# A change to a kernel

A Trainium2 kernel in Tile. Each change is traced through the code before it is run; then its result is given, and at the end why.

## The inputs

From the reference program:

~~~python
kernel_name = 'mk_conv_attn_hybrid_d2_conv_nchw256_68f6f3'
~~~

The reference program's inputs, by name, type and shape:

~~~text
x: float32 [2, 256, 64, 64]
L0_conv_W_in: float32 [256, 512]
L0_conv_conv_w: float32 [256, 4]
L0_conv_conv_b: float32 [256]
L0_conv_W_x: float32 [256, 48]
L0_conv_W_dt: float32 [16, 256]
L0_conv_b_dt: float32 [256]
L0_conv_A_log: float32 [256, 16]
L0_conv_D: float32 [256]
L0_conv_W_out: float32 [256, 256]
L1_attn_ln_gamma: float32 [256]
L1_attn_ln_beta: float32 [256]
L1_attn_f_in_proj_w: float32 [1024, 256]
L1_attn_f_conv_w: float32 [512, 1, 4]
L1_attn_f_conv_b: float32 [512]
L1_attn_f_x_proj_w: float32 [48, 512]
L1_attn_f_dt_proj_w: float32 [512, 16]
L1_attn_f_dt_proj_b: float32 [512]
L1_attn_f_A_log: float32 [512, 16]
L1_attn_f_D: float32 [512]
L1_attn_f_out_proj_w: float32 [256, 512]
L1_attn_b_in_proj_w: float32 [1024, 256]
L1_attn_b_conv_w: float32 [512, 1, 4]
L1_attn_b_conv_b: float32 [512]
L1_attn_b_x_proj_w: float32 [48, 512]
L1_attn_b_dt_proj_w: float32 [512, 16]
L1_attn_b_dt_proj_b: float32 [512]
L1_attn_b_A_log: float32 [512, 16]
L1_attn_b_D: float32 [512]
L1_attn_b_out_proj_w: float32 [256, 512]
L1_ffn_Wr: float32 [256, 8]
L1_ffn_br: float32 [8]
L1_ffn_W1: float32 [8, 256, 256]
L1_ffn_b1: float32 [8, 256]
L1_ffn_g1: float32 [8, 256]
L1_ffn_be1: float32 [8, 256]
L1_ffn_m1: float32 [8, 256]
L1_ffn_v1: float32 [8, 256]
L1_ffn_W2: float32 [8, 256, 256]
L1_ffn_b2: float32 [8, 256]
L1_ffn_g2: float32 [8, 256]
L1_ffn_be2: float32 [8, 256]
L1_ffn_m2: float32 [8, 256]
L1_ffn_v2: float32 [8, 256]
L1_ffn_Wo: float32 [8, 256, 256]
L1_ffn_bo: float32 [8, 256]
~~~

## The kernel

This version passes the check below. Parts that the changes do not touch are left out, as marked.

~~~python
from contextlib import ExitStack
import concourse.bass as bass
import concourse.tile as tile
from concourse import mybir
from concourse.masks import make_identity
from concourse._compat import with_exitstack
F32 = mybir.dt.float32
AF = mybir.ActivationFunctionType
ALU = mybir.AluOpType
AX = mybir.AxisListType
P = 128
NB, C, L = 2, 256, 4096
KC = C // P
T = 512
NCH = L // T
NS = 16
DTR = 16
XC = 64
QN = 8
SG = 4
CG = P // SG
POOL_C = (0, 2, 5)
POOL_HALF = (4, 0)
SUMS = {(0, 0): (-1,), (2, 0): (0, 1), (4, 0): (2, 3), (6, 0): (4,), (7, 0): (5, 6)}
POOL_AT = {0: "b3", 1: "c0 b4", 2: "b5", 3: "c2 b6", 4: "b7", 5: "h4 b8", 6: "c5 b9", 7: "b10"}
HUGE = 1e37
TILES = [(r, col, (col - r) % 2) for r, col in ((0, 0), (1, 1), (0, 1), (1, 0))]
SLOTS = {
    2: dict(xs=(-23, -22), conv=(-20,), dbc=-16, dt=(-14, -13), z=(-10, -9), out=(7, 8)),
    4: dict(
        xs=(-31, -30, -24, -23), conv=(-26, -21), dbc=-17, dt=(-15, -13, -11, -9), z=(-6, -5, -3, -2),
# ... lines 32 to 37 stand in the diff
ACT_ROOM, ACT_BEHIND = 2.6, 1.2
V_CW, V_CB, V_DB, V_D, V_A = 0, 4, 5, 6, 7
NV = V_A + NS
M_B, M_G, M_BE, M_M, M_V = range(5)
class Scan:
    def __init__(self, params, din, batch, layer, flip):
        self.params, self.din, self.nj = params, din, din // P
        self.batch, self.layer, self.flip = batch, layer, flip
    def cols(self, c):
        c = NCH - 1 - c if self.flip else c
        return slice(c * T, (c + 1) * T)
class Slots:
    QUEUES = ("sp", "pe", "act", "dve0", "dve", "pool", "pe2")
    def __init__(self):
        self.at = {}
        self.products, self.acts, self.banks = {}, {}, []
    def count(self, slot, products=0, acts=0, banks=()):
        self.products[slot] = self.products.get(slot, 0) + products
        self.acts[slot + 1] = self.acts.get(slot + 1, 0) + acts
        self.banks.extend((slot, slot + n, 1) for n in banks)
    def put(self, slot, queue, fn):
        self.at.setdefault((slot, queue), []).append(fn)
# ... lines 60 to 63 left out
        for slot in range(first, end):
# ... lines 65 to 67 left out
def hybrid_kernel(ctx: ExitStack, tc: tile.TileContext, a: dict, out: bass.AP):
    nc = tc.nc
    PSUM = bass.MemoryType.PSUM
    DRAM = bass.MemoryType.DRAM
    const = ctx.enter_context(tc.tile_pool(name="const", bufs=1))
    drp = ctx.enter_context(tc.tile_pool(name="drp", bufs=1, space=DRAM))
    ident = const.tile([P, P], F32, name="ident")
    make_identity(nc, ident)
    columns = const.tile([P, 6], F32, name="columns")
    one_col, eps3, eps5, eps10, huge, mean_col = (columns[:, k : k + 1] for k in range(6))
    for column, value in (
        (one_col, 1.0), (eps3, 1e-3), (eps5, 1e-5), (eps10, 1e-10), (huge, HUGE), (mean_col, 1.0 / C),
# ... lines 80 to 95 left out
    t_dram = [drp.tile([P, KC, L], F32, name=f"t_dram{b}") for b in range(NB)]
    n2_dram = [drp.tile([P, NCH, KC, T], F32, name=f"n2_dram{b}") for b in range(NB)]
    nf_dram = [drp.tile([P, NCH, KC, T], F32, name=f"nf_dram{b}") for b in range(NB)]
    sc = const.tile([P, 2, E, KC], F32, name="sc")
    of = const.tile([P, 2, E, KC], F32, name="of")
    wr = const.tile([P, KC, E], F32, name="wr")
    br = const.tile([P, E], F32, name="br")
    early, u_dram, featured = {}, {}, set()
    def rsqrt(dst, src, eps, scale=1.0):
        nc.scalar.activation(dst, src, AF.Ln, bias=eps, scale=scale)
        nc.scalar.activation(dst, dst, AF.Exp, scale=-0.5)
    def over_channels(t):
        return t.rearrange("p (o t) -> p o t", o=1).to_broadcast([P, KC, T])
    with ExitStack() as st:
        wp = st.enter_context(tc.tile_pool(name="wp", bufs=1))
        wk = st.enter_context(tc.tile_pool(name="wk", bufs=1))
        bcp = st.enter_context(tc.tile_pool(name="bcp", bufs=4))
        bcd = st.enter_context(tc.tile_pool(name="bcd", bufs=2, space=DRAM))
        bqp = st.enter_context(tc.tile_pool(name="bqp", bufs=6))
        ps_y = st.enter_context(tc.tile_pool(name="ps_y", bufs=1, space=PSUM))
        ps_d = st.enter_context(tc.tile_pool(name="ps_d", bufs=2, space=PSUM))
        psp = st.enter_context(tc.tile_pool(name="psp", bufs=3, space=PSUM))
        lngb = const.tile([P, 2, KC], F32, name="lngb")
        nc.sync.dma_start(lngb, a["ln_gb"])
        one_row = const.tile([P, 1], F32, name="one_row")
        nc.sync.dma_start(one_row, a["one_row"])
        stack = const.tile([P, CG], F32, name="stack")
        nc.vector.tensor_reduce(
            stack, ident.rearrange("p (c s) -> p c s", s=SG), AX.X, ALU.add
        )
        half = const.tile([P, P // 2], F32, name="half")
        nc.vector.tensor_reduce(half, ident.rearrange("p (s c) -> p c s", s=2), AX.X, ALU.add)
        nc.vector.tensor_scalar(half, half, 0.5, None, ALU.mult)
        sl = Slots()
# ... lines 130 to 151 stand in the diff
                w["out"] = wp.tile([P, nj, C], F32, tag="w_out", name=f"w_out_{tag}")
                nc.sync.dma_start(w["out"], job.params["W_out"].rearrange("(j p) n -> p j n", p=P))
            def small():
# ... lines 155 to 160 stand in the diff
                    nc.scalar.mul(
                        w["conv"][:, j, k, :], half, w["vec"][:, j, V_CW + k : V_CW + k + 1]
                    )
            def diagonal(j):
                if j == 0:
                    job.diagonal = wp.tile([P, nj, P], F32, tag="w_d", name=f"w_d_{tag}")
                nc.scalar.mul(
                    job.diagonal[:, j, :].rearrange("p (q c) -> p q c", q=SG),
                    ident.rearrange("p (c q) -> p q c", q=SG), w["vec"][:, j, V_D : V_D + 1],
                )
# ... lines 171 to 188 stand in the diff
            return st6
        def group_norm(st6, jobs_of, tag):
            mv = wk.tile([P, KC, 2], F32, tag="mv", name=f"mv_{tag}")
            for k in range(KC):
                nc.vector.bn_aggr(mv[:, k, :], st6[:, k, :, :].rearrange("p c s -> p (c s)"))
            mean, var = mv[:, :, 0], mv[:, :, 1]
            g16 = wk.tile([P, T], F32, tag="th", name=f"g16_{tag}", bufs=3)
            g16, blk8 = g16[:, : P // 8], g16[:, P : 2 * P]
            nc.vector.tensor_reduce(g16, ident.rearrange("p (g k) -> p g k", k=8), AX.X, ALU.add)
            nc.vector.tensor_scalar(
                blk8.rearrange("p (g k) -> p g k", k=8),
                g16.rearrange("p (g o) -> p g o", o=1).to_broadcast([P, P // 8, 8]),
                1.0 / 8, None, ALU.mult,
            )
            ps = psp.tile([P, T], F32, tag="ps", name=f"gm_{tag}")
            nc.tensor.matmul(ps[:, :KC], blk8, mean, start=True, stop=True)
            dm = wk.tile([P, KC], F32, tag="dm", name=f"dm_{tag}")
            nc.vector.tensor_tensor(dm, mean, ps[:, :KC], ALU.subtract)
            nc.vector.tensor_tensor(dm, dm, dm, ALU.mult)
            nc.vector.tensor_tensor(dm, dm, var, ALU.add)
            nc.tensor.matmul(ps[:, KC : 2 * KC], blk8, dm, start=True, stop=True)
            gs = wp.tile([P, KC], F32, tag="gn_s", name=f"gn_s_{tag}", bufs=2)
            rsqrt(gs, ps[:, KC : 2 * KC], eps5)
            gb = wp.tile([P, KC], F32, tag="gn_b", name=f"gn_b_{tag}", bufs=2)
            nc.vector.scalar_tensor_tensor(gb, ps[:, :KC], -1.0, gs, ALU.mult, ALU.mult)
            jobs_of.gs, jobs_of.gb = gs, gb
        l0 = dict(W_in=a["l0_W_in"], W_x=a["l0_W_x"], W_dt=a["l0_W_dt"], W_out=a["l0_W_out"], vec=a["l0_vec"], bias=a["l0_bias"])
        lf, lb = (
            {k: a[f"{d}_{k}"] for k in ("W_in", "W_x", "W_dt", "W_out", "vec", "bias")} for d in "fb"
        )
        kinds = [(l0, 256, 0, False), (lf, 512, 1, False), (lb, 512, 1, True)]
        jobs = [Scan(p, d, b, layer, flip) for b in range(NB) for p, d, layer, flip in kinds]
        steps = [(job, c) for job in jobs for c in range(NCH)]
        starts = [sum(8 * job.nj for job, _ in steps[:i]) for i in range(len(steps) + 1)]
        cks = [{} for _ in steps]
        tags = [f"{n}_{c}" for n in range(len(jobs)) for c in range(NCH)]
        def norm(i):
# ... lines 226 to 231 stand in the diff
                def load():
                    alloc()
                    nc.sync.dma_start(ck["nx"], n2_dram[b][:, NCH - 1 - c, :, :])
                sl.put(s0 - 44, "sp", load)
                return
            def load_x():
                ck["x"] = wk.tile([P, KC, T], F32, tag="x", name=f"x_{tag}")
                src = t_dram[b] if job.layer else a["x"][b].rearrange("(k p) l -> p k l", p=P)
                nc.sync.dma_start(ck["x"], src[:, :, s])
            if job.layer == 0:
                def scale():
                    alloc()
                    for k in range(KC):
                        nc.scalar.activation(
                            ck["nx"][:, k, :], ck["x"][:, k, :], AF.Identity,
                            bias=job.gb[:, k : k + 1], scale=job.gs[:, k : k + 1],
                        )
                sl.put(s0 - 32, "sp", load_x)
                sl.put(s0 - 25, "act", scale)
                return
            def mean():
                ck["ps"] = psp.tile([P, T], F32, tag="ps", name=f"mean_{tag}")
# ... lines 254 to 257 left out
            def centre():
                ck["cen"] = wk.tile([P, KC, T], F32, tag="cen", name=f"cen_{tag}")
                nc.vector.tensor_tensor(ck["cen"], ck["x"], over_channels(ck["ps"]), ALU.subtract)
            def square():
                alloc()
                nc.scalar.activation(ck["nx"], ck["cen"], AF.Square)
            def variance():
                ck["var"] = psp.tile([P, T], F32, tag="ps", name=f"var_{tag}")
                for k in range(KC):
                    nc.tensor.matmul(
                        ck["var"], mean_w, ck["nx"][:, k, :], start=(k == 0), stop=(k == KC - 1)
                    )
            def roots():
                ck["r1"] = psp.tile([P, T], F32, tag="ps", name=f"r1_{tag}")
                rsqrt(ck["r1"], ck["var"], eps5)
                rsqrt(ck["var"], ck["var"], eps10, scale=1.0 + 1e-5)
            def divide():
                nc.vector.tensor_tensor(ck["nx"], ck["cen"], over_channels(ck["r1"]), ALU.mult)
                nc.vector.tensor_tensor(ck["cen"], ck["cen"], over_channels(ck["var"]), ALU.mult)
            def add():
                nc.gpsimd.tensor_tensor(ck["x"], ck["x"], ck["nx"], ALU.add)
            def affine():
                for k in range(KC):
                    nc.scalar.activation(
                        ck["nx"][:, k, :], ck["cen"][:, k, :], AF.Identity,
                        bias=lngb[:, 1, k : k + 1], scale=lngb[:, 0, k : k + 1],
                    )
            def store():
                nc.sync.dma_start(n2_dram[b][:, c, :, :], ck["nx"])
                nc.sync.dma_start(t_dram[b][:, :, s], ck["x"])
            for d, queue, fn in (
                (-48, "sp", load_x), (-44, "pe", mean), (-43, "dve", centre), (-42, "act", square),
                (-41, "pe", variance), (-40, "act", roots), (-39, "dve", divide), (-39, "pool", add),
                (-35 if c else -38, "act", affine), (-34, "sp", store),
            ):
                sl.put(s0 + d + (6 if c == 0 else 0), queue, fn)
            s0 += 6 if c == 0 else 0
            sl.count(s0 - 44, 2, 0, (1,))
            sl.count(s0 - 43, 0, 1)
            sl.count(s0 - 41, 2, 4, (2,))
            sl.count(s0 - 40, 0, 0, (1,))
            sl.count(s0 - (36 if c else 39), 0, 2.3)
        def in_proj(job, ck, half, j, name):
            ps = psp.tile([P, T], F32, tag="ps", name=name)
# ... lines 302 to 314 stand in the diff
                    ps[0] = in_proj(job, ck, 0, j, f"xs_{tag}_{j}")
                def act():
                    pair = slice(j // 2 * 2, j // 2 * 2 + 2)
                    if j % 2 == 0:
                        ck["xs", j // 2] = wk.tile([P, 2, T + 3], F32, tag="xs", name=f"xs_{tag}_{j}")
                        nc.scalar.copy(ck["xs", j // 2][:, :, 0:3], job.kept[:, pair, :])
                    nc.scalar.copy(ck["xs", j // 2][:, j % 2, 3:], ps[0])
                    if j % 2:
                        nc.scalar.copy(job.kept[:, pair, :], ck["xs", j // 2][:, :, T:])
                return (0, "pe", pe), (1, "act", act)
            def conv(jp):
                v, th = {}, {}
                def pe():
                    for r in range(2):
                        v[r] = psp.tile([P, T], F32, tag="ps", name=f"conv_{tag}_{jp}{r}")
                    for k in range(5):
# ... lines 331 to 337 stand in the diff
                def act(r):
                    j = 2 * jp + r
                    th[r] = wk.tile([P, T], F32, tag="th", name=f"thx_{tag}_{j}", bufs=3)
# ... lines 341 to 349 stand in the diff
                    (2, "dve0", lambda: dve(0)), (3, "dve0", lambda: dve(1)),
                )
            def x_proj():
                v = {}
                def pe():
# ... lines 355 to 366 stand in the diff
                return (0, "pe", pe), (1, "act", act)
            def softplus(j):
                v = {}
# ... lines 370 to 376 stand in the diff
                    nc.scalar.activation(v["dt"], v["ps"], AF.Abs)
                    nc.scalar.activation(v["dt"], v["dt"], AF.Exp, scale=-1.0)
                    nc.scalar.activation(v["dt"], v["dt"], AF.Ln, bias=one_col)
                def dve():
                    nc.vector.scalar_tensor_tensor(v["dt"], v["ps"], 0.0, v["dt"], ALU.max, ALU.add)
                def pool():
# ... lines 383 to 390 stand in the diff
                    (0, "pe", pe), (1, "act", act), (2, "dve", dve), (2, "pool", pool),
                    (3, "sp", lambda: store("dt")), (4, "sp", lambda: store("xdt")),
                )
            def gate(j):
                v = {}
                def pe():
                    v["ps"] = in_proj(job, ck, 1, j, f"z_{tag}_{j}")
                def act():
# ... lines 399 to 407 stand in the diff
                for d, queue, fn in work:
# ... lines 409 to 415 stand in the diff
                put(at["dt"][j], softplus(j))
                sl.count(s0 + at["dt"][j], 1, 3, (2,))
                sl.count(s0 + at["z"][j], 2, 1, (2,))
            for jp in range(nj // 2):
                put(at["conv"][jp], conv(jp))
                sl.count(s0 + at["conv"][jp], 5, 1, (1, 2))
# ... lines 422 to 428 stand in the diff
        quads = [
            (i, jp, n) for i, (job, _) in enumerate(steps) for jp in range(job.nj // 2) for n in range(QN)
        ]
        nq = len(quads)
        bq, da, y = {}, {}, {}
        pending, wanted = [], []
        def at(g):
            i, jp, n = quads[g]
            return i, 2 * jp + n // SG, n % SG
        def load_states(i, h, sg):
            t = bcp.tile([P, T], F32, tag=f"bc{h}", name=f"bc{h}_{tags[i]}_{sg}", bufs=4)
            src = cks[i]["bc"][h, sg * SG : (sg + 1) * SG, :]
# ... lines 441 to 443 left out
            cks[i]["bc", h, sg] = t
        def load_rep(i, key, j):
            t = wk.tile([P, SG, T], F32, tag=f"r{key}", name=f"r{key}_{tags[i]}_{j}", bufs=2)
            src = cks[i]["rep", key, j].rearrange("(c o q) t -> c o (q t)", o=1, q=SG)
# ... lines 448 to 450 left out
            cks[i]["r" + key, j] = t
            if key == "dt":
# ... lines 453 to 457 left out
        def emit_cut(i, j):
            t, job = cks[i]["rdt", j], steps[i][0]
            a0 = cks[i]["a0", j] = wk.tile([P, 2, SG], F32, tag="a0", name=f"a0_{tags[i]}_{j}", bufs=2)
            for k in range(2):
                q = 2 * k + 1
                nc.scalar.activation(
                    a0[:, k, :], job.w["a"][:, j, q * SG : (q + 1) * SG], AF.Exp, scale=t[:, q, 0:1]
                )
            nc.scalar.activation(t[:, 1::2, 0], t[:, 1::2, 0], AF.Identity, scale=0.0, bias=huge)
        def load_later(i):
            for sg, (b, c) in enumerate(((-12, -6), (-10, -2), (-8, -2), (-6, 0))):
                pending.append((starts[i] + b, ("bc",), lambda sg=sg: load_states(i, 0, sg), i))
                pending.append((starts[i] + c, ("bc",), lambda sg=sg: load_states(i, 1, sg), i))
            for j in range(steps[i][0].nj):
                for key, off in (("xdt", (-10, -12)[j % 2]), ("dt", -9)):
                    pending.append(
                        (starts[i] + 8 * j + off, ("rep", key, j), lambda j=j, key=key: load_rep(i, key, j), i)
                    )
            pending.sort(key=lambda p: p[0])
# ... lines 477 to 481 left out
        def want_b(*gs):
            wanted.extend(g for g in gs if g < nq)
            while wanted:
                i, j, sg = at(wanted[0])
                if ("bc", 0, sg) not in cks[i] or ("rxdt", j) not in cks[i]:
# ... lines 487 to 490 left out
        def emit_b(g):
# ... lines 492 to 494 left out
            nc.gpsimd.tensor_tensor(bq[g], ck["rxdt", j], over_groups(ck["bc", 0, sg]), ALU.mult)
        def emit_decay(g, h):
# ... lines 497 to 500 left out
            da[g, h] = ps_d.tile([P, 2, T], F32, tag="da", name=f"da_{g}_{h}")
            for k in range(2):
                q = 2 * h + k
                nc.scalar.activation(
                    da[g, h][:, k, :], cks[i]["rdt", j][:, q, :], AF.Exp,
                    scale=steps[i][0].w["a"][:, j, q * SG + sg : q * SG + sg + 1],
                )
        def emit_join(g, h):
# ... lines 509 to 511 left out
            if c:
                nc.scalar.activation(
                    bq[g][:, q, 0:1], job.h[:, j, sg, q : q + 1], AF.Identity,
                    scale=cks[i]["a0", j][:, h, sg : sg + 1], bias=bq[g][:, q, 0:1],
# ... lines 516 to 519 left out
        def emit_scan(g, h):
# ... lines 521 to 524 left out
            nc.vector.tensor_tensor_scan(
                b if on_pool(g, h) else d, d, b,
                job.h[:, j, sg, 2 * h : 2 * h + 1] if c else 0.0, ALU.mult, ALU.add,
            )
        def emit_times_c(g, h):
            i, j, sg = at(g)
            d, two = da[g, h], slice(2 * h, 2 * h + 2)
            nc.vector.tensor_tensor(
                bq[g][:, two, :], d,
                cks[i]["bc", 1, sg].rearrange("p (o t) -> p o t", o=1).to_broadcast([P, 2, T]), ALU.mult,
            )
        def emit_carry(g, h):
            i, j, sg = at(g)
            d, two = da.pop((g, h)), slice(2 * h, 2 * h + 2)
            if not on_pool(g, h):
                nc.scalar.copy(steps[i][0].h[:, j, sg, two], d[:, :, T - 1])
        def emit_times_c_quad(g, groups=SG):
# ... lines 542 to 544 left out
            nc.gpsimd.tensor_tensor(
                b, b,
                cks[i]["bc", 1, sg].rearrange("p (o t) -> p o t", o=1).to_broadcast([P, groups, T]), ALU.mult,
# ... lines 548 to 555 left out
        def emit_skip(i, j):
            y[i, j] = ps_y.tile([P, T], F32, tag="y", name=f"y_{i}_{j}")
            nc.tensor.matmul(
                y[i, j], steps[i][0].diagonal[:, j, :], cks[i]["xc", j], start=True, stop=False
            )
        def emit_gate(i, j):
            sz = cks[i]["sz", j]
# ... lines 563 to 574 left out
                v[m] = psp.tile([P, T], F32, tag="ps", name=f"o_{tag}_{m}")
# ... lines 576 to 593 left out
        def features(b, c, v, s0):
            featured.add((b, c))
            def mean():
                v["ps"] = psp.tile([P, T], F32, tag="ps", name=f"fmean_{b}{c}")
# ... lines 598 to 608 left out
            def variance():
# ... lines 610 to 614 left out
            def divide():
# ... lines 616 to 626 left out
        def scales():
# ... lines 628 to 636 left out
            def shift():
                bn = v["bn"]
                nc.vector.tensor_tensor(sc, sc, bn[:, :, M_G], ALU.mult)
                nc.vector.tensor_tensor(of, bn[:, :, M_B], bn[:, :, M_M], ALU.subtract)
                nc.vector.tensor_tensor(of, of, sc, ALU.mult)
                nc.vector.tensor_tensor(of, of, bn[:, :, M_BE], ALU.add)
                nc.vector.tensor_scalar(wr, wr, 1.0 / NB, None, ALU.mult)
            sl.put(s0 - 17, "sp", load)
            sl.put(s0 - 12, "act", lambda: rsqrt(sc, v["bn"][:, :, M_V], eps3))
            sl.put(s0 - 11, "dve", shift)
        def experts():
            last = 2 * nq + 15
            banks = sorted(sl.banks, key=lambda r: r[0])
# ... lines 650 to 656 left out
            def sums_in(slot):
                n, h = divmod(slot % 16, 2)
                return 1.25 * len(SUMS.get((n, h), ())) + (1 if (n, h) in ((2, 0), (6, 0)) else 0)
# ... lines 660 to 662 left out
            def follows(l):
# ... lines 664 to 669 left out
                elif k:
# ... lines 671 to 673 left out
                if any(n >= len(times[w]) for w, n, _ in waits):
                    return None
                return max([todo[k][0] + 3] + [times[w][n] + d for w, n, d in waits])
            for slot in range(last):
                behind = max(0.0, behind) + sl.products.get(slot, 0) + sums_in(slot) - PE_ROOM
                act_behind = max(0.0, act_behind) + sl.acts.get(slot + 1, 0) - ACT_ROOM
                for l in (2, 1, 1, 0, 0):
                    at = follows(l)
                    if at is None or slot < at:
# ... lines 683 to 694 left out
        def emit_experts(put):
            ew, before = {}, {}
            def layer(x, dst, l, m, e, key):
                def pe():
                    ps = key["ps", l, m] = psp.tile([P, T], F32, tag="ps", name=f"e{l}{m}_{key['tag']}")
                    for k in range(KC):
                        nc.tensor.matmul(
                            ps, ew[l][:, k, m * P : (m + 1) * P], key[x][:, k, :],
                            start=(k == 0), stop=(k == KC - 1),
                        )
                def act():
                    if dst not in key:
                        key[dst] = wk.tile([P, KC, T], F32, tag=f"e{dst}", name=f"e{dst}_{key['tag']}")
                    if l == 2:
                        nc.scalar.copy(key[dst][:, m, :], key["ps", l, m])
                    else:
                        nc.scalar.activation(
                            key[dst][:, m, :], key["ps", l, m], AF.Relu,
                            bias=of[:, l, e, m : m + 1], scale=sc[:, l, e, m : m + 1],
                        )
                return pe, act
            def load_w(l, e, tag):
                ew[l] = wk.tile([P, KC, C], F32, tag=f"ew{l}", name=f"ew{l}_{tag}")
                nc.sync.dma_start(ew[l], a[("W1", "W2", "Wo")[l]][e].rearrange("(k p) n -> p k n", p=P))
            n = {}
            def load_n(b, c):
                n[b, c] = wk.tile([P, KC, T], F32, tag="en", name=f"en_{b}{c}")
                nc.sync.dma_start(n[b, c], nf_dram[b][:, c, :, :])
            def store(b, c, e, key, by):
                u = u_dram[b, c, e] = drp.tile([P, KC, T], F32, name=f"u_{b}{c}{e}")
                by.dma_start(u, key["u"])
            for b, c, e, times in put:
                key = {"tag": f"{b}{c}_{e}"}
                early[b, c] = e + 1
                if e == 0:
                    at = max(before.get(0, 0) + 3, min(r[0] for r in ready if r[1:] == (b, c)))
                    sl.put(at, "sp", lambda b=b, c=c: load_n(b, c))
                sl.put(times[0], "pe2", lambda b=b, c=c, key=key: key.update(n=n[b, c]))
                for l, (x, dst) in enumerate((("n", "h1"), ("h1", "h2"), ("h2", "u"))):
                    at = before.get(l, times[0] - 6) + 3
                    sl.put(at, "sp", lambda l=l, e=e, key=key: load_w(l, e, key["tag"]))
                    for m in range(KC):
                        slot = before[l] = times[l * KC + m]
                        pe, act = layer(x, dst, l, m, e, key)
# ... lines 739 to 741 left out
                queue = "pool" if times[-1] + 3 > 2 * nq - 8 else "sp"
                sl.put(times[-1] + 3, queue, lambda b=b, c=c, e=e, key=key, by=by: store(b, c, e, key, by))
        ready = []
        st6 = stats_of(0)
        for q in range(4):
# ... lines 747 to 749 left out
            )
            for k in range(KC):
                for h in range(2):
                    nc.vector.bn_stats(st6[:, k, 2 * q + h, :], t[:, k, h, :])
        group_norm(st6, jobs[0], "0")
        for i in range(len(steps)):
            norm(i)
            prepare(i)
            load_later(i)
            finish(i)
        scales()
        experts()
        st6 = stats_of(1)
# ... lines 763 to 769 stand in the diff
            def stat():
                for k in range(KC):
                    nc.vector.bn_stats(st6[:, k, n, :], v["x"][:, k, :])
# ... lines 773 to 780 stand in the diff
        emit_decay(0, 0)
        in_order()
        done = []
        for g in range(nq):
            i, jp, n = quads[g]
            for h in range(2):
                slot = 2 * g + h
                sl.run(slot, "sp")
                flush(slot)
                if (n, h) in ((2, 0), (6, 0)):
                    emit_skip(i, 2 * jp + n // SG)
                sl.run(slot, "pe")
                for m in SUMS.get((n, h), ()):
# ... lines 794 to 809 left out
                if h == 0:
                    for what in POOL_AT.get(n, "").split():
# ... lines 812 to 814 left out
                        elif what[0] == "h":
# ... lines 816 to 822 left out
        emit_gate(i, steps[i][0].nj - 1)
        sl.run_all(2 * nq, 2 * nq + 24)
        assert not sl.at
    with ExitStack() as st:
# ... lines 827 to 832 left out
        first = {(b, i): early.get((b, i), 0) for b in range(NB) for i in range(NCH)}
        rest, whole = [], []
        for i in range(NCH - 1, -1, -1):
            (whole if all(first[b, i] == E for b in range(NB)) else rest).append(i)
        rest.sort(key=lambda i: sum(first[b, i] for b in range(NB)))
        def load_n(i):
            if (0, i) in n:
                return
            for b in range(NB):
# ... lines 842 to 847 left out
        def layer_norm(i):
            for b in range(NB):
# ... lines 850 to 852 left out
                mean = psp.tile([P, T], F32, tag="ps", name=f"mean_m{i}{b}")
# ... lines 854 to 858 left out
                var = psp.tile([P, T], F32, tag="ps", name=f"var_m{i}{b}")
# ... lines 860 to 863 left out
                nc.vector.tensor_tensor(v, v, over_channels(r), ALU.mult)
        def both(i):
            n["sum", i] = mk.tile([P, KC, T], F32, tag="nm", name=f"nm_{i}", bufs=1)
            nc.gpsimd.tensor_tensor(n["sum", i], n[0, i], n[1, i], ALU.add)
        def logits(i):
            lt = psp.tile([P, q, E], F32, tag="ps", name=f"lt_{i}")
# ... lines 870 to 876 left out
            nc.vector.tensor_tensor(
                w, lt, br.rearrange("p (o e) -> p o e", o=1).to_broadcast([P, q, E]), ALU.add
# ... lines 879 to 886 left out
            nc.vector.tensor_reduce(sm, w, AX.X, ALU.add)
            nc.vector.reciprocal(sm, sm)
            nc.vector.tensor_tensor(w, w, over_experts(sm), ALU.mult)
        def spread(i):
            pt = psp.tile([P, T], F32, tag="ps", name=f"wt_{i}")
# ... lines 892 to 895 left out
            w_dram = drp.tile([E, T], F32, name=f"w_dram{i}")
# ... lines 897 to 903 left out
        def load_x(i):
            for b in range(NB):
                x[b, i] = mk.tile([P, KC, T], F32, tag="x", name=f"x_{i}{b}", bufs=6)
                nc.sync.dma_start(x[b, i], t_dram[b][:, :, i * T : (i + 1) * T])
        def bias(i):
            bi = mk.tile([P, KC, T], F32, tag="bi", name=f"bi_{i}", bufs=1)
            for m in range(KC):
                ps = psp.tile([P, T], F32, tag="ps", name=f"bi_{i}_{m}")
# ... lines 912 to 934 left out
        def load_w(name, e):
            we[name, e] = mw.tile([P, KC, C], F32, name=f"{name}_{e}")
            nc.sync.dma_start(we[name, e], a[name][e].rearrange("(k p) n -> p k n", p=P))
        def layer(x, l, e, tag):
            h = mk.tile([P, KC, T], F32, tag=f"h{l}", name=f"h{l}_{tag}", bufs=2 + 2 * l)
            for m in range(KC):
                ps = psp.tile([P, T], F32, tag="ps", name=f"hp{l}_{tag}_{m}")
# ... lines 942 to 946 left out
                nc.scalar.activation(
                    h[:, m, :], ps, AF.Relu,
                    bias=of[:, l, e, m : m + 1], scale=sc[:, l, e, m : m + 1],
                )
            return h
        def weigh(b, i, e, h):
            nc.vector.tensor_tensor(h, h, over_channels(wb[i][:, e, :]), ALU.mult)
        def last_layer(b, i, e, h):
# ... lines 955 to 963 left out
            if ends:
                nc.vector.tensor_tensor(x[b, i], y[b, i], x[b, i], ALU.add)
                store(b, i)
        pairs = [
            (b, i, e) for i in rest
            for e in (order if i == rest[0] else range(E)) for b in range(NB) if e >= first[b, i]
        ]
        side = {i: [] for i in rest}
        for at, i in enumerate(rest):
# ... lines 973 to 977 left out
            ahead = []
            for j in whole[at : at + 1] + after:
                ahead += routes(j)
            every = max(1, len(now) // max(1, len(ahead)))
            while now or ahead:
                work += ahead[:1] + now[:every]
                ahead, now = ahead[1:], now[every:]
# ... lines 985 to 996 left out
        waiting = []
        done = {i: 0 for i in rest}
        count = {i: sum(p[1] == i for p in pairs) for i in rest}
        for at, (b, i, e) in enumerate(pairs):
# ... lines 1001 to 1003 left out
            h = layer(n[b, i], 0, e, f"{i}_{e}_{b}")
            h = layer(h, 1, e, f"{i}_{e}_{b}")
            if at == 0:
                logits(i)
            elif at == 1:
                spread(i)
            for p in {0: [], 1: [], 2: waiting[:1], 3: waiting[1:]}.get(at, waiting[-1:]):
# ... lines 1011 to 1024 left out
def kernel(**inputs):
# ... lines 1026 to 1029 left out
    def parts(v):
        v = v.reshape(-1, P, *v.shape[1:])
        return np.ascontiguousarray(np.swapaxes(v, 0, 1))
    def tiled(din):
        o = np.empty(din, np.int64)
        for jp in range(din // (2 * P)):
            for r, col, j in TILES:
                at, of = (2 * jp + r) * P + 64 * col, (2 * jp + j) * P + 64 * r
                o[at : at + 64] = np.arange(of, of + 64)
        return o
    def summed(din):
        return tiled(din).reshape(-1, CG, SG).swapaxes(1, 2).reshape(-1)
    def z_last(w):
        din = w.shape[1] // 2
        return np.concatenate([w[:, :din], w[:, din:][:, summed(din)]], axis=1)
    def vec(conv_w, conv_b, dt_b, D, A_log):
        o = tiled(len(D))
        conv_b, dt_b, D, A_log = conv_b[o], dt_b[o], D[o], A_log[summed(len(D))]
        cols = [conv_w.reshape(-1, 4), conv_b[:, None], dt_b[:, None], D[:, None]]
        nj = A_log.shape[0] // P
        decay = A_log.reshape(nj, SG, CG, NS // SG, SG).transpose(2, 4, 0, 1, 3).reshape(P, nj, NS)
        return np.concatenate([parts(np.concatenate(cols, axis=1)), decay], axis=2)
    def x_cols(w):
        w = w[tiled(w.shape[0])]
        o = np.zeros((w.shape[0], XC), w.dtype)
        o[:, :DTR] = w[:, :DTR]
        o[:, DTR + 1 : DTR + 1 + 2 * NS] = w[:, DTR:]
        return o
    def dt_rows(w, b):
        w, b = w[:, tiled(w.shape[1])], b[tiled(w.shape[1])]
        o = np.zeros((XC, w.shape[1]), w.dtype)
        o[:DTR] = w
        o[DTR] = b
        return o
    arrays = {"x": g["x"].reshape(NB, C, L)}
    def bias_row(b):
        o = np.zeros((P, len(b) // P, P // 2), b.dtype)
        o[:: P // 2] = b.reshape(-1, 2, P // 2).transpose(1, 0, 2)
        return o
    arrays["one_row"] = np.zeros((P, 1), np.float32)
    arrays["one_row"][DTR] = 1.0
    l0 = {k[8:]: v for k, v in g.items() if k.startswith("L0_conv_")}
    arrays["l0_W_in"] = z_last(l0["W_in"])
    arrays["l0_W_out"] = l0["W_out"][summed(l0["W_out"].shape[0])]
    arrays["l0_W_x"] = x_cols(l0["W_x"])
    arrays["l0_W_dt"] = dt_rows(l0["W_dt"], l0["b_dt"])
    arrays["l0_bias"] = bias_row(l0["conv_b"])
    arrays["l0_vec"] = vec(l0["conv_w"], l0["conv_b"], l0["b_dt"], l0["D"], l0["A_log"])
    for d in "fb":
        l1 = {k[10:]: v for k, v in g.items() if k.startswith(f"L1_attn_{d}_")}
        arrays[f"{d}_W_in"] = z_last(l1["in_proj_w"].T)
        arrays[f"{d}_W_x"] = x_cols(l1["x_proj_w"].T)
        arrays[f"{d}_W_dt"] = dt_rows(l1["dt_proj_w"].T, l1["dt_proj_b"])
        arrays[f"{d}_W_out"] = l1["out_proj_w"].T[summed(l1["out_proj_w"].shape[1])]
        arrays[f"{d}_bias"] = bias_row(l1["conv_b"])
        arrays[f"{d}_vec"] = vec(l1["conv_w"], l1["conv_b"], l1["dt_proj_b"], l1["D"], l1["A_log"])
    arrays["ln_gb"] = np.stack(
# ... lines 1087 to 1089 left out
    for k in ("Wr", "W1", "W2", "Wo", "bo"):
        arrays[k] = ffn[k]
    arrays["br"] = ffn["br"].reshape(1, E)
    bn = np.stack([np.stack([ffn[f"{n}{l}"] for n in ("b", "g", "be", "m", "v")]) for l in (1, 2)])
    arrays["bn"] = bn.reshape(2, 5, E, KC, P).transpose(4, 0, 1, 2, 3)
    arrays = {f"in_{k}": np.ascontiguousarray(v) for k, v in arrays.items()}
    nc = bacc.Bacc("TRN2", target_bir_lowering=False, num_devices=1)
    aps = {
        k[3:]: nc.dram_tensor(k, v.shape, mybir.dt.from_np(v.dtype), kind="ExternalInput").ap()
        for k, v in arrays.items()
    }
    out = nc.dram_tensor("out_0", (NB, C, L), F32, kind="ExternalOutput").ap()
    with tile.TileContext(nc) as tc:
        hybrid_kernel(tc, aps, out)
    r = run_bass_kernel_spmd(nc, [arrays], core_ids=[0])
    return r.results[0]["out_0"].reshape(g["x"].shape)
~~~

## The check

Each version is built for the chip and then run in the instruction-level simulator with its race detector on. The run must end, and the outputs must be finite and agree with the reference within bounds. A version can fail by a data race, a semaphore race, a deadlock, NaN or inf, wrong values, a read of memory that it has not written, or a refusal by the build. The simulator fills memory that was never written with NaN and refuses most reads of bytes that still belong to an earlier tile. Tile gives a tile its slot at its first write; tiles of one tag take their slots in the order in which the code first writes them, while other ready work may be reordered; a deadlock over slots is found when the kernel is built.

## Change 1, to the kernel above

~~~diff
--- before.py
+++ after.py
@@ -32,6 +32,9 @@
         out=(16, 18),
     ),
 }
+AHEAD = 3
+AHEAD_SLOTS = dict(x=6, scale=9, xs=(11, 12), conv=(14,), dbc=18, dt=(20, 22), z=(28, 31))
+NARROW_W = {"w_in0": "ew0", "w_in1": "ew1", "w_conv": "eh2"}
 FIRST = -60
 E = 8
 PE_ROOM, PE_BEHIND = 3.8, 2.5
@@ -130,22 +133,31 @@
         def load_weights(job, tag, s0):
             nj, w = job.nj, {}
             job.w = w
+            job.matrices = jobs[0].w if job is jobs[AHEAD] else w
+            def weight(key, home, shape, name):
+                if job.layer:
+                    w[key] = wp.tile(shape, F32, tag=home, name=f"{name}_{tag}")
+                elif key == "dt":
+                    w[key] = w["x_dt"][: shape[0], nj * XC : nj * XC + shape[1]]
+                elif key == "x":
+                    w["x_dt"] = wk.tile([P, KC * C], F32, tag="ew2", name=f"{name}_{tag}")
+                    w[key] = w["x_dt"][:, : nj * XC].rearrange("p (j n) -> p j n", j=nj)
+                else:
+                    w[key] = wk.tile(shape, F32, tag=NARROW_W[home], name=f"{name}_{tag}")
             def load_small():
                 w["vec"] = wp.tile([P, nj, NV], F32, tag="vec", name=f"vec_{tag}", bufs=2)
                 nc.sync.dma_start(w["vec"], job.params["vec"])
             def load_conv():
-                w["conv"] = wp.tile([P, nj, 5, P // 2], F32, tag="w_conv", name=f"w_conv_{tag}")
+                weight("conv", "w_conv", [P, nj, 5, P // 2], "w_conv")
                 nc.sync.dma_start(w["conv"][:, :, 4, :], job.params["bias"])
             def load_x():
-                w["x"] = wp.tile([P, nj, XC], F32, tag="w_x", name=f"w_x_{tag}")
+                weight("x", "w_x", [P, nj, XC], "w_x")
                 nc.sync.dma_start(w["x"], job.params["W_x"].rearrange("(j p) n -> p j n", p=P))
             def load_dt():
-                w["dt"] = wp.tile([XC, job.din], F32, tag="w_dt", name=f"w_dt_{tag}")
+                weight("dt", "w_dt", [XC, job.din], "w_dt")
                 nc.sync.dma_start(w["dt"], job.params["W_dt"])
             def load_in(half):
-                w["in", half] = wp.tile(
-                    [P, KC, job.din], F32, tag=f"w_in{half}", name=f"w_in{half}_{tag}"
-                )
+                weight(("in", half), f"w_in{half}", [P, KC, job.din], f"w_in{half}")
                 src = job.params["W_in"].rearrange("(k p) n -> p k n", p=P)
                 nc.sync.dma_start(w["in", half], src[:, :, half * job.din : (half + 1) * job.din])
             def load_out():
@@ -155,6 +167,7 @@
                 w["a"] = wp.tile([P, nj, NS], F32, tag="w_a", name=f"w_a_{tag}", bufs=2)
                 nc.scalar.activation(w["a"], w["vec"][:, :, V_A:], AF.Exp)
                 nc.scalar.mul(w["a"], w["a"], -1.0)
+            def halve():
                 nc.scalar.mul(w["conv"][:, :, 4, :], w["conv"][:, :, 4, :], 0.5)
             def taps(j):
                 for k in range(4):
@@ -171,18 +184,24 @@
             for j in range(nj):
                 sl.put(s0 + 8 * j - 2, "act", lambda j=j: diagonal(j))
             sl.put(s0 - 39, "sp", load_small)
+            sl.put(s0 - 31, "act", small)
+            sl.put(s0 + 19, "sp", load_out)
+            if job is jobs[AHEAD]:
+                return
             sl.put(s0 - 34, "sp", load_conv)
             sl.put(s0 - 30, "sp", load_x)
             sl.put(s0 - 26, "sp", load_dt)
             sl.put(s0 - 36, "sp", lambda: load_in(0))
             sl.put(s0 - 24, "sp", lambda: load_in(1))
-            sl.put(s0 - 31, "act", small)
+            sl.put(s0 - 31, "act", halve)
             for j in range(nj):
                 sl.put(s0 - 31 + j, "act", lambda j=j: taps(j))
-            sl.put(s0 + 19, "sp", load_out)
         def start_job(job, tag):
             job.h = wp.tile([P, job.nj, SG, SG], F32, tag="h_state", name=f"h_state_{tag}", bufs=2)
-            job.kept = wp.tile([P, job.nj, 3], F32, tag="kept", name=f"kept_{tag}")
+            if job is not jobs[AHEAD]:
+                keep(job, "kept", tag)
+        def keep(job, home, tag):
+            job.kept = wp.tile([P, job.nj, 3], F32, tag=home, name=f"kept_{tag}")
             nc.vector.memset(job.kept, 0.0)
         def stats_of(b):
             st6 = wp.tile([P, KC, NCH, nc.vector.BN_STATS_DIM], F32, tag="st6", name=f"st6_{b}")
@@ -226,6 +245,8 @@
             (job, c), ck, tag, s0 = steps[i], cks[i], tags[i], starts[i]
             s = job.cols(c)
             b = job.batch
+            if job is jobs[AHEAD]:
+                return
             def alloc():
                 ck["nx"] = wk.tile([P, KC, T], F32, tag="nx", name=f"nx_{tag}", bufs=2)
             if job.flip:
@@ -302,13 +323,40 @@
             for k in range(KC):
                 rhs = ck["nx"][:, k, ::-1] if job.flip else ck["nx"][:, k, :]
                 nc.tensor.matmul(
-                    ps, job.w["in", half][:, k, j * P : (j + 1) * P], rhs,
+                    ps, job.matrices["in", half][:, k, j * P : (j + 1) * P], rhs,
                     start=(k == 0), stop=(k == KC - 1),
                 )
             return ps
         def prepare(i):
             (job, c), ck, tag, s0 = steps[i], cks[i], tags[i], starts[i]
             nj, at = job.nj, SLOTS[job.nj]
+            ahead = job is jobs[AHEAD]
+            def of_chunk(key, j, bufs, home):
+                if not ahead:
+                    ck[key, j] = wk.tile([P, T], F32, tag=key, name=f"{key}_{tag}_{j}", bufs=bufs)
+                else:
+                    if j == 0:
+                        ck[key] = wk.tile([P, KC, T], F32, tag=home, name=f"{key}_{tag}")
+                    ck[key, j] = ck[key][:, j, :]
+                return ck[key, j]
+            def stored(key):
+                ck[key, "d"] = drp.tile([P, KC, T], F32, name=f"{key}d_{tag}")
+                nc.sync.dma_start(ck[key, "d"], ck[key])
+            def loaded(key, j, bufs):
+                ck[key, j] = wk.tile([P, T], F32, tag=key, name=f"{key}_{tag}_{j}", bufs=bufs)
+                nc.sync.dma_start(ck[key, j], ck[key, "d"][:, j, :])
+            def scaled():
+                ck["nx"] = wk.tile([P, KC, T], F32, tag="en", name=f"nx_{tag}")
+                for k in range(KC):
+                    nc.scalar.activation(
+                        ck["nx"][:, k, :], ck["x"][:, k, :], AF.Identity,
+                        bias=job.gb[:, k : k + 1], scale=job.gs[:, k : k + 1],
+                    )
+            def load_x():
+                ck["x"] = wk.tile([P, KC, T], F32, tag="eh1", name=f"x_{tag}")
+                nc.sync.dma_start(
+                    ck["x"], a["x"][job.batch].rearrange("(k p) l -> p k l", p=P)[:, :, job.cols(c)]
+                )
             def xs(j):
                 ps = {}
                 def pe():
@@ -331,7 +379,7 @@
                         for r, col, j in TILES:
                             rows = slice(64 * r, 64 * r + 64)
                             nc.tensor.matmul(
-                                v[r][64 * col : 64 * col + 64, :], job.w["conv"][rows, 2 * jp + j, k, :],
+                                v[r][64 * col : 64 * col + 64, :], job.matrices["conv"][rows, 2 * jp + j, k, :],
                                 ck["xs", jp][rows, j, k : k + T] if k < 4 else one_col[rows, :].to_broadcast([P // 2, T]),
                                 start=(k == 0), stop=(k == 4),
                             )
@@ -341,9 +389,8 @@
                     nc.scalar.activation(th[r], v[r], AF.Tanh)
                 def dve(r):
                     j = 2 * jp + r
-                    ck["xc", j] = wk.tile([P, T], F32, tag="xc", name=f"xc_{tag}_{j}", bufs=6)
                     nc.vector.scalar_tensor_tensor(
-                        ck["xc", j], th[r], 1.0, v[r], ALU.add, ALU.mult
+                        of_chunk("xc", j, 6, "eh1"), th[r], 1.0, v[r], ALU.add, ALU.mult
                     )
                 return (
                     (0, "pe", pe), (1, "act", lambda: act(0)), (2, "act", lambda: act(1)),
@@ -355,12 +402,15 @@
                     v["ps"] = psp.tile([P, T], F32, tag="ps", name=f"dbc_{tag}")
                     for j in range(nj):
                         nc.tensor.matmul(
-                            v["ps"][:XC], job.w["x"][:, j, :], ck["xc", j], start=(j == 0), stop=(j == nj - 1)
+                            v["ps"][:XC], job.matrices["x"][:, j, :], ck["xc", j], start=(j == 0), stop=(j == nj - 1)
                         )
                 def act():
                     ck["dbc"] = wk.tile([XC, T], F32, tag="dbc", name=f"dbc_{tag}")
                     nc.scalar.activation(ck["dbc"], v["ps"][:XC], AF.Identity, bias=one_row[:XC])
-                    ck["bc"] = bcd.tile([2, NS, T], F32, tag="bc", name=f"bcd_{tag}")
+                    ck["bc"] = (
+                        drp.tile([2, NS, T], F32, name=f"bcd_{tag}") if ahead
+                        else bcd.tile([2, NS, T], F32, tag="bc", name=f"bcd_{tag}")
+                    )
                     nc.sync.dma_start(
                         ck["bc"].rearrange("h s t -> (h s) t"), ck["dbc"][DTR + 1 : DTR + 1 + 2 * NS, :]
                     )
@@ -370,7 +420,7 @@
                 def pe():
                     v["ps"] = psp.tile([P, T], F32, tag="ps", name=f"dt_{tag}_{j}")
                     nc.tensor.matmul(
-                        v["ps"], job.w["dt"][:, j * P : (j + 1) * P], ck["dbc"], start=True, stop=True
+                        v["ps"], job.matrices["dt"][:, j * P : (j + 1) * P], ck["dbc"], start=True, stop=True
                     )
                 def act():
                     v["dt"] = wk.tile([P, T], F32, tag="th", name=f"sp_{tag}_{j}", bufs=3)
@@ -383,8 +433,9 @@
                     v["xdt"] = wk.tile([P, T], F32, tag="xdt", name=f"xdt_{tag}_{j}", bufs=2)
                     nc.gpsimd.tensor_tensor(v["xdt"], v["dt"], ck["xc", j], ALU.mult)
                 def store(key):
-                    d = ck["rep", key, j] = bcd.tile(
-                        [P, T], F32, tag=f"{key}{j}", name=f"{key}d_{tag}_{j}"
+                    d = ck["rep", key, j] = (
+                        drp.tile([P, T], F32, name=f"{key}d_{tag}_{j}") if ahead
+                        else bcd.tile([P, T], F32, tag=f"{key}{j}", name=f"{key}d_{tag}_{j}")
                     )
                     nc.sync.dma_start(d, v[key])
                 return (
@@ -399,9 +450,8 @@
                     v["th"] = wk.tile([P, T], F32, tag="th", name=f"thz_{tag}_{j}", bufs=3)
                     nc.scalar.activation(v["th"], v["ps"], AF.Tanh, scale=0.5)
                 def dve():
-                    ck["sz", j] = wk.tile([P, T], F32, tag="sz", name=f"sz_{tag}_{j}", bufs=8)
                     nc.vector.scalar_tensor_tensor(
-                        ck["sz", j], v["th"], 1.0, v["ps"], ALU.add, ALU.mult
+                        of_chunk("sz", j, 8, "eu"), v["th"], 1.0, v["ps"], ALU.add, ALU.mult
                     )
                 return (0, "pe", pe), (1, "act", act), (2, "dve", dve)
             def put(slot, work):
@@ -409,7 +459,17 @@
                     sl.put(s0 + slot + d, queue, fn)
             if c == 0:
                 load_weights(job, tag, s0)
-                sl.put(s0 + at["xs"][0], "act", lambda: start_job(job, tag))
+                sl.put(s0 + SLOTS[nj]["xs"][0], "act", lambda: start_job(job, tag))
+            if ahead:
+                for j in range(nj):
+                    sl.put(s0 + 8 * j - 10, "sp", lambda j=j: loaded("xc", j, 6))
+                    sl.put(s0 + 8 * j - 4, "sp", lambda j=j: loaded("sz", j, 8))
+                at, s0 = AHEAD_SLOTS, starts[NCH + c]
+                if c == 0:
+                    sl.put(s0 + at["xs"][0], "act", lambda: keep(job, "kept_ahead", tag))
+                put(at["x"], [(0, "sp", load_x), (at["scale"] - at["x"], "act", scaled)])
+                put(at["conv"][0] + 5, [(0, "sp", lambda: stored("xc"))])
+                put(at["z"][-1] + 4, [(0, "sp", lambda: stored("sz"))])
             for j in range(nj):
                 put(at["xs"][j], xs(j))
                 sl.count(s0 + at["xs"][j], 2, 1, (1,))
@@ -422,7 +482,7 @@
                 sl.count(s0 + at["conv"][jp] + 1, 0, 1)
             put(at["dbc"], x_proj())
             sl.count(s0 + at["dbc"], nj, 1, (1,))
-            for slot, table in ((at["dt"][0], "natural_log_exp_and_others"), (at["z"][0], "exp_and_others")):
+            for slot, table in () if ahead else ((at["dt"][0], "natural_log_exp_and_others"), (at["z"][0], "exp_and_others")):
                 put(slot, [(0, "act", lambda table=table: nc.scalar.preload_act_table_set(table))])
             for j in range(nj):
                 put(at["z"][j], gate(j))
@@ -763,7 +823,7 @@
         def chunk_stats(n, s0):
             v = {}
             def load():
-                v["x"] = wk.tile([P, KC, T], F32, tag="x", name=f"xst_{n}")
+                v["x"] = wk.tile([P, KC, T], F32, tag="eu", name=f"xst_{n}")
                 nc.sync.dma_start(
                     v["x"], a["x"][1].rearrange("(k p) l -> p k l", p=P)[:, :, n * T : (n + 1) * T]
                 )
@@ -773,8 +833,8 @@
             sl.put(s0, "sp", load)
             sl.put(s0 + 4, "dve", stat)
         for n in range(NCH):
-            chunk_stats(n, starts[2 * NCH + n // 2] + 16 * (n % 2))
-        sl.put(starts[2 * NCH + 5], "dve", lambda: group_norm(st6, jobs[len(jobs) // NB], "1"))
+            chunk_stats(n, 14 * n + 3)
+        sl.put(starts[NCH] - 11, "dve", lambda: group_norm(st6, jobs[AHEAD], "1"))
         sl.run_all(FIRST, 0)
         flush(0)
         want_b(0, 1, 2)
~~~

### Trace

1. Hunks in order.
 - Constants: `AHEAD = 3`, `AHEAD_SLOTS`, `NARROW_W` (tags `ew0`, `ew1`, `eh2`).
 - `load_weights`: layer-0 matrices except `W_out` move from `wp` to `wk` tags `ew0/ew1/ew2/eh2`; `job.matrices` is added; the job ahead skips its loads of these matrices; `halve` is split from `small`.
 - `start_job`/`keep`: a separate tag `kept_ahead`.
 - `norm` returns early for the job ahead.
 - `prepare`: helpers `of_chunk`, `stored`, `loaded`, `scaled`, `load_x` on tags `eh1`, `en`, `eu`, plus DRAM tiles from `drp`.
 - conv, x_proj, softplus and gate read `job.matrices`; `bc` and `rep` move to `drp` for the job ahead.
 - Scheduling: the projections of the job ahead run at `starts[NCH + c]`; table preloads are skipped for it.
 - `chunk_stats` uses tag `eu` at `14 * n + 3`; `group_norm` runs at `starts[NCH] - 11`.

2. Which slots? `jobs` is l0, lf, lb for batch 0, then for batch 1, so `jobs[3]` is batch 1's l0 with nj=2. Layer-0 chunks take 16 slots and layer-1 chunks 32. So job 1 starts at 128, job 2 at 384 and job 3 at 640. Work ahead for chunk c has base B = 128 + 32c: c=0 gives 128, c=3 gives 224, c=7 gives 352. `put` reads `s0` from the enclosing function, and the `loaded` slots and `load_weights(job, tag, s0)` use the old value before `at, s0 = AHEAD_SLOTS, starts[NCH + c]`. The rebinding is sound.

3. Do the moved weights fit, and stay alive? `x_dt` has 512 columns; `x` takes 0..127 and `dt` takes 128..383. The load of x (s0-30) creates `x_dt` before the load of dt (s0-26) slices it. conv takes 2·5·64·4 = 2560 B in a tag whose `[P, KC, T]` tile takes 4096 B. The last matmul ahead from these tiles is the z projection at 352+31 = 383. The experts' data come from combined outputs after the flipped job, which starts at 384, so `ew0` and its siblings are rewritten later.

4. Are the statistics ready in time? Loads are at 3, 17, ..., 101, with `bn_stats` four slots later, the last at 105. `group_norm` is at 117 and the first `scaled` at 128+9 = 137. It writes `jobs[AHEAD].gs` and `gb`, the names that `scaled` reads. `eu` next holds `sz`, from slot 128+30. Ordered.

5. Does tag `xs`, one slot, interleave? Job 1's next chunk has base B+32, so its xs acts fall at B+2, B+3, B+9 and B+10, with conv on the PE at B+6 and B+11. The acts ahead fall at B+12 and B+13, with conv at B+14; the following chunk's act is at B+34. Every reader of a tile comes before the next tile's first write. `keep` is queued at 139 on `act`, before the first read of `kept` at 140.

6. Tag `eh1`: x is loaded at B+6 and read at B+9; `xc` is written at B+16 and B+17, stored at B+19 and last read on the Pool at B+24; the next x comes at B+38. Tag `en` is written at B+9, last read at B+31, and written again at B+41. The one-slot rule holds for both.

7. `th` (three) and `xdt` (two) in softplus. Job 1's dt slots are B+17, 19, 21, 23; those ahead are B+20 and B+22. `th` is first written at 18, 20, 21, 22, 23, 24 past B, and the `dt` stores are at 20, 22, 23, 24, .... The write at 23 needs the tile of 20, stored at 22; the write at 24 needs that of 21, stored at 23. `xdt` is written at 19, 21, 22, 23, 24, 25; the write at 22 needs the tile of 19, stored at 21; the write at 24 needs that of 22, stored at 24 with `sp` earlier in the slot. These interleave.

8. Does `dbc` interleave too? The line is `ck["dbc"] = wk.tile([XC, T], F32, tag="dbc", name=f"dbc_{tag}")` with no `bufs`, and the pool is `tc.tile_pool(name="wk", bufs=1)`. There is one slot for the tag.
 For job 1's next chunk, `dbc=-17` puts x_proj on the PE at B+15 and its act write at B+16. The readers on the PE are `job.matrices["dt"][:, j * P : (j + 1) * P], ck["dbc"]` at B+17, 19, 21, 23.
 For the job ahead, `dbc=18` puts x_proj on the PE at B+18 and the act that first writes a new `dbc` tile at B+19. Its readers on the PE are at B+20 and B+22.
 With c=0: the tile of job 1 chunk 1 is written at 144 and read at 145, 147, 149 and 151; the tile ahead is first written at 147 in the act queue. Two reads of the older tile remain, at 149 and 151.

9. Could the scheduler run those two reads first? The act write waits for the slot, which is released after all accessors of the older tile, the matmuls of 149 and 151 included. Those matmuls write new tiles of tag `ps`. The matmul ahead at 148, `v["ps"] = psp.tile([P, T], F32, tag="ps", name=f"dt_{tag}_{j}")`, writes an earlier `ps` tile, and tiles of one tag are first written in code order. So 149 must follow 148 on tag `ps`. The matmul of 148 reads the new `dbc`, which the act of 147 has not written. The cycle is: act 147 → release of the old `dbc` → matmul 149 → `ps` order behind matmul 148 → act 147. Reordering other ready work does not break it, and free `ps` banks do not matter. The body of `in_order()` is left out, and the cycle does not need it.

10. Does it happen on each chunk? c=3: writes at 240 and 243, older reads left at 245 and 247. c=7: job 2's chunk 0 starts at 384, so its `dbc` is written at 368 and read to 375; the tile ahead is first written at 371. It overlaps every time. In the version before, all layer-1 reads end at -9 and the next `dbc` came 32 slots after the last, so one slot sufficed there.

11. Remaining places. The tables ahead fall inside job 1's windows: tanh of conv at B+15 and B+16 before the natural-log preload at B+17; Abs, Exp and Ln at B+21 and B+23 before the exp preload at B+26. As the Trainium skill's ScalarE page states, a pass of the compiler back end puts a load before each activation that needs one. `stored("xc")` at B+19 follows both `xc` writes, and `stored("sz")` at B+35 follows the write at B+33; `loaded` runs from slot 630 on and reads DRAM tiles with unique names. The 64-row operands from `x_dt` match the 64 rows of `dbc`. No second fault appears here.

12. Weighing. The buffers of steps 3 to 7 have matched lifetimes. Tag `dbc` has one slot and two overlapping lifetimes, first at slots 144 to 151, and the order of tag `ps` closes the cycle on every schedule. The forecast is a deadlock over slots, found when the kernel is built.

Verdict before the run: it deadlocks (chance of passing: 5 in 100).

### Result

The version deadlocked.

~~~text
DeadlockException: Deadlock detected!
Tile dbc_3_0_3270 (needed by I-3271, InstActivation from kernel.py::409) is waiting for a slot of tag 'dbc' of pool 'wk' (bufs=1); all of that tag's slots are held by dbc_1_1_3224.
If the tiles on a line above must be live at the same time, raise bufs= for their tag or give some of them another tag.
  line 1162, in kernel: with tile.TileContext(nc) as tc:
~~~

## Trying a fix

Steps 8 and 9 found it: dbc_3_0, first written at slot 147, waits for dbc_1_1, still read at 149 and 151, with `bufs=1`. The chunk ahead needs separate storage. Tag `eu` is idle from B+19 to B+22, so no new space is needed.

~~~diff
--- before.py
+++ after.py
@@ -406,5 +406,5 @@
                         )
                 def act():
-                    ck["dbc"] = wk.tile([XC, T], F32, tag="dbc", name=f"dbc_{tag}")
+                    ck["dbc"] = wk.tile([XC, T], F32, tag="eu" if ahead else "dbc", name=f"dbc_{tag}")
                     nc.scalar.activation(ck["dbc"], v["ps"][:XC], AF.Identity, bias=one_row[:XC])
                     ck["bc"] = (
~~~

The tile ahead no longer asks for the slot of `dbc_1_1`. On `eu` the last statistics read is at 105, `dbc` lives from B+19 to B+22, `sz` from B+30 to B+35, and the next `dbc` comes at B+51. Its 2048 bytes fit the 4096-byte slot. The remaining risk is a second cycle, perhaps over the three `ps` banks around B+20 to B+25, or a fault in left-out expert scheduling. Chance of passing: 80 in 100.

The patched version passed the check.

The pass confirms that the one slot of tag `dbc`, shared by both streams, was the only obstacle the check met and that the three `ps` banks close no second cycle; it was not run on a chip. The patch cures the fault and keeps the work ahead whole. It gives up a little freedom: each `dbc` ahead after the first now waits for the store of the previous chunk's `sz` on `eu`, due at B+3, and each `sz` waits for the last read of its chunk's `dbc`. That the experts leave `eu` free rests on left-out lines. The message also offers a higher `bufs=` for the tag, which would take more space; that was not tried.

## Why change 1 failed

The rule is Tile's: a tag has as many slots as its `bufs`, a slot is released after all accessors of its tile, and first writes of a tag keep code order. The link over `ps` is likely; the message names only holder and waiter.

In the kernel before the change one stream used the tag: for a layer-1 chunk, write at s0-16, last read at s0-9, next write at s0+16.

The build stopped, so no program exists.

The trace in hindsight. The forecast was right. Step 8 decided it, and step 9 closed the cycle.

Step 3's sentence that `ew0` and its siblings "are rewritten later" by the experts rests on left-out lines; step 9 named `in_order()` as unseen and did not need it. The slot lists also take the left-out body of `Slots` for granted, and the named pair fits them. The failing build did not test steps 4 to 7 or 11 in full. The patched version keeps those slot numbers and passed, which agrees with them, though no run tested one of them alone.

To carry over. When a change moves a second stream of work in among another's slots, list for each tag they share the first write and last read of every tile in both streams. A first write that finds all `bufs` slots held deadlocks if the last use of the tile whose slot it needs must follow work that needs the new tile; with `bufs=1` one overlapping tile is enough to hold them all.
